# A change to a kernel

A Trainium2 kernel in raw Bass. Each change is traced through the code before it is run; then its result is given, and at the end why.

## The inputs

From the reference program:

~~~python
kernel_name = 'mk_decoder_preln_d4_seqx_r4_42b31f'
~~~

The reference program's inputs, by name, type and shape:

~~~text
x: float32 [8, 256, 256]
ctx_1024: float32 [8, 256, 256]
L0_attn_Wq: float32 [16, 16]
L0_attn_Wk: float32 [16, 16]
L0_attn_Wv: float32 [16, 16]
L0_xattn_Wq: float32 [256, 256]
L0_xattn_bq: float32 [256]
L0_xattn_Wk: float32 [256, 256]
L0_xattn_bk: float32 [256]
L0_xattn_Wv: float32 [256, 256]
L0_xattn_bv: float32 [256]
L0_xattn_Wo: float32 [256, 256]
L0_xattn_bo: float32 [256]
L0_ffn_w_router: float32 [8, 256]
L0_ffn_w_gate: float32 [8, 704, 256]
L0_ffn_w_up: float32 [8, 704, 256]
L0_ffn_w_down: float32 [8, 256, 704]
L1_attn_decay_logit: float32 [256]
L1_attn_W: float32 [256, 256]
L1_attn_b: float32 [256]
L1_attn_conv_w: float32 [256, 1, 5]
L1_attn_conv_b: float32 [256]
L1_xattn_Wq: float32 [16, 256, 16]
L1_xattn_Wk: float32 [16, 256, 16]
L1_xattn_Wv: float32 [16, 256, 16]
L1_xattn_Wo: float32 [256, 256]
L1_xattn_bo: float32 [256]
L1_ffn_w_router: float32 [256]
L1_ffn_W_qkv: float32 [768, 256]
L1_ffn_W_out: float32 [256, 256]
L1_ffn_g1: float32 [256]
L1_ffn_g2: float32 [256]
L1_ffn_W1: float32 [682, 256]
L1_ffn_W2: float32 [682, 256]
L1_ffn_W3: float32 [256, 682]
L2_attn_w_fc: float32 [256, 256]
L2_attn_w_proj: float32 [256, 256]
L2_attn_ln_g: float32 [256]
L2_attn_ln_b: float32 [256]
L2_xattn_wq: float32 [256, 1024]
L2_xattn_wk: float32 [256, 1024]
L2_xattn_wv: float32 [256, 1024]
L2_xattn_wo: float32 [1024, 256]
L2_xattn_bo: float32 [256]
L2_xattn_w1: float32 [256, 1024]
L2_xattn_b1: float32 [1024]
L2_xattn_w2: float32 [1024, 256]
L2_xattn_b2: float32 [256]
L2_xattn_ln1_g: float32 [256]
L2_xattn_ln1_b: float32 [256]
L2_xattn_ln2_g: float32 [256]
L2_xattn_ln2_b: float32 [256]
L2_ffn_Wg: float32 [8, 256]
L2_ffn_W1: float32 [8, 256, 1024]
L2_ffn_b1: float32 [8, 1024]
L2_ffn_W2: float32 [8, 1024, 256]
L2_ffn_b2: float32 [8, 256]
L3_attn_W_attn: float32 [256, 768]
L3_attn_b_attn: float32 [768]
L3_attn_W_proj: float32 [256, 256]
L3_attn_b_proj: float32 [256]
L3_attn_rel_pos_emb: float32 [16, 256, 16]
L3_xattn_weight: float32 [256, 128]
L3_xattn_kp_w: float32 [256, 256]
L3_xattn_kp_b: float32 [256]
L3_ffn_k0: bool [512, 1024]
L3_ffn_k1: bool [1024, 1024]
L3_ffn_k2: bool [1024, 256]
L3_ffn_s0: float32 []
L3_ffn_s1: float32 []
L3_ffn_s2: float32 []
~~~

## The kernel

This version passes the check below. Parts that the changes do not touch are left out, as marked.

~~~python
import itertools
from contextlib import ExitStack
import numpy as np
import concourse.bass as bass
from concourse import mybir
F32 = mybir.dt.float32
BF16 = mybir.dt.bfloat16
U8 = mybir.dt.uint8
I32 = mybir.dt.int32
U32 = mybir.dt.uint32
ALU = mybir.AluOpType
ACT = mybir.ActivationFunctionType
AX_X = mybir.AxisListType.X
P = 128
B, T, D = 8, 256, 256
TILES = B * T // P
DC = D // P
GROUPS = 4
# ... lines 19 to 30 left out
        self.k, self.name, self.engine, self.unit = k, name, engine, unit
        self.sem = k.ctx.enter_context(k.nc.semaphore(name))
        self.reserved = self.raised = 0
    def reserve(self, n):
        events = Events(self, self.reserved, n)
        self.reserved += n
        return events
class Events:
    def __init__(self, signal, base, n):
        self.counter, self.base, self.n = signal, base, n
# ... lines 41 to 43 left out
    def up(self):
        s = self.counter
        assert self.base <= s.raised < self.base + self.n, (s.name, s.raised, self.base, self.n)
        s.raised += 1
        s.k.last[s.engine] = (self, s.raised - self.base)
        return s.sem
# ... lines 50 to 52 left out
    def wait_ge(self, events, i=None):
        value = events.value(events.n if i is None else i)
        if value > self.seen.get(events.counter.name, 0):
            self.eng.wait_ge(events.counter.sem, value)
            self.seen[events.counter.name] = value
    def step(self, instruction):
        s = self.steps
        events = s.reserve(1)
        instruction.then_inc(events.up(), 1)
        self.wait_ge(events, 1)
# ... lines 63 to 66 left out
    def add(self, engine, banks=1, at=None):
# ... lines 68 to 93 left out
    def filled(self, u):
        return self.fill, u + 1
# ... lines 96 to 104 left out
class Core:
    def __init__(self, nc, d, ctx):
        self.nc, self.d, self.ctx = nc, d, ctx
        self.signals, self.last, self.emptied = {}, {}, [None] * 8
        self.pe, self.dve, self.act, self.pool, self.sp = (
            Queue(eng, self.counter(name + "_step", name)) for name, eng in
            (("pe", nc.tensor), ("dve", nc.vector), ("act", nc.scalar), ("pool", nc.gpsimd), ("sp", nc.sync)))
# ... lines 112 to 129 left out
        small, ones_wide = sb("small", [P, 1536]), sb("ones_wide", [P, T])
        self.small, self.ones_wide = small[:, :], ones_wide[:, :]
# ... lines 132 to 150 left out
    def counter(self, name, engine, unit=1):
        if name not in self.signals:
            self.signals[name] = Signal(self, name, engine, unit)
        return self.signals[name]
# ... lines 155 to 167 left out
def copied(k, engine, out, in_, scale=None, bias=None):
    nc = k.nc
    if engine == "act":
        if scale is None and bias is None:
            return nc.scalar.copy(out, in_)
        return nc.scalar.activation(out, in_, ACT.Identity, bias=0.0 if bias is None else bias,
                                    scale=1.0 if scale is None else scale)
# ... lines 175 to 208 left out
class Norm:
# ... lines 210 to 217 left out
        self.twice = k.slab[8][:, 656:2704].rearrange("p (i c) -> p i c", c=D)
# ... lines 219 to 250 left out
    def dve_zT(self, last):
        self.dve_z(last)
        for g in self.next("dve", last):
            self.copy_turned(g, 0)
    def copy_turned(self, g, c):
        k = self.k
        q, engine = ((k.dve, "dve"), (k.act, "act"))[c]
# ... lines 258 to 278 left out
    def act_twice(self, last):
        k = self.k
        self.act_z(last)
        if self.gain:
            for g in self.next("twice", last):
# ... lines 284 to 289 left out
                for i in range(4 * g, 4 * g + 4):
                    m = k.nc.scalar.activation(self.twice[:, i % 8, :], k.z[:, i, :], ACT.Copy,
                                               scale=k.second_scale[:, i:i + 1])
                m.then_inc(self.twice_in.up(), 1)
    def act_zT(self, last):
        for g in self.next("act", last):
            self.act_twice(g)
            self.copy_turned(g, 1)
    def pe_final(self, g):
        self.pe_zT(g - 2)
    def pe_zT(self, last):
        k, nc = self.k, self.k.nc
        for g in self.next("pe", last):
            if self.gain:
                k.pe.wait_ge(self.twice_in, g + 1)
            else:
                for mark in self.z_in(4 * g + 3):
                    k.pe.wait_ge(*mark)
            for c in range(DC):
                if k.emptied[6 + c]:
                    k.pe.wait_ge(*k.emptied[6 + c])
                k.emptied[6 + c] = (self.zT[c], g + 1)
                bank = k.psum[:, 512 * (6 + c):512 * (7 + c)]
                for j in range(4):
                    src = self.twice[:, (4 * g + j) % 8, :] if self.gain else k.z[:, 4 * g + j, :]
                    t = nc.tensor.transpose(bank[:, P * j:P * j + P], src[:, P * c:P * c + P], k.ident)
                t.then_inc(self.turned.up(), 1)
# ... lines 317 to 339 left out
        self.k, self.norm, self.row = k, norm, row
# ... lines 341 to 350 left out
        self.k, self.uses, self.norm, self.srcT, self.w, self.bias = k, uses, norm, srcT, w, bias
# ... lines 352 to 384 left out
    def __init__(self, k, uses, dst, wT, src, groups=GROUPS, bias=None):
        self.k, self.uses, self.dst, self.wT, self.src, self.groups, self.bias = k, uses, dst, wT, src, groups, bias
# ... lines 387 to 413 left out
    def __init__(self, k, uses, src, dst, tiles, scale=None, bias=None):
        self.k, self.uses, self.src, self.dst, self.scale, self.bias = k, uses, src, dst, scale, bias
# ... lines 416 to 442 left out
class Fetch:
    def __init__(self, k, *loads, gain=None, signal="weights_loaded"):
        self.k, self.list, self.gain = k, loads, gain
        self.loaded = k.loads(signal, len(loads))
    def sp(self):
        if self.gain:
            loaded, out, src = self.gain
            self.k.nc.sync.dma_start(out, src).then_inc(loaded.up(), 16)
        for out, src in self.list:
            self.k.nc.sync.dma_start(out, src).then_inc(self.loaded.up(), 16)
# ... lines 453 to 464 left out
class L0Attention(Stage):
    def __init__(self, k):
        self.k, small = k, k.small
# ... lines 468 to 472 left out
        self.fetch = Fetch(k, (self.wq, k.d["L0_attn_Wq"]), (self.wk, k.d["L0_attn_Wk"]), (self.wvT, k.d["L0_attn_WvT"]))
        self.norm = Norm(k)
# ... lines 475 to 483 left out
    def pe(self):
        k, nc, pe, use = self.k, self.k.nc, self.k.pe, self.uses
        pe.wait_ge(self.fetch.loaded)
# ... lines 487 to 508 left out
    def act(self):
# ... lines 510 to 512 left out
        self.k.nc.scalar.activation(self.s, self.s, ACT.Exp, scale=1.0 / float(D) ** 0.5).then_inc(self.exps.up(), 1)
        for g in range(GROUPS):
            self.next.norm.act_final(g)
    def dve(self):
# ... lines 517 to 537 left out
        nc.vector.tensor_tensor(s4, s4, over, ALU.subtract).then_inc(self.shifted.up(), 1)
# ... lines 539 to 559 left out
class L0Autocorrelation(Stage):
# ... lines 561 to 578 left out
        self.fetch = Fetch(k, (self.ctx, by_tile(d["ctx"])),
                           *[(w, by_chunk(d["L0_xattn_" + n])) for w, n in
                             ((self.wk, "WkT"), (self.wv, "WvT"), (self.wq, "WqT"), (self.wo, "WoT"))],
                           *[(r, d["L0_xattn_" + n]) for r, n in
                             ((self.bq, "bq"), (self.bk, "bk"), (self.bv, "bv"))],
                           (self.bo, d["L0_xattn_bo"].to_broadcast([P, D])))
        self.norm = Norm(k, turned=False)
        self.bias = Bias(k, self.norm, self.bo)
# ... lines 587 to 624 left out
    def pe(self):
        k, nc, pe, use = self.k, self.k.nc, self.k.pe, self.uses
        pe.wait_ge(k.fourier_loaded)
        pe.wait_ge(self.fetch.loaded)
# ... lines 629 to 656 left out
        self.product.norm = self.next.norm
# ... lines 658 to 675 left out
    def act(self):
# ... lines 677 to 681 left out
        nc.scalar.activation(w, corr, ACT.Exp, bias=neg, scale=1.0 / HD).then_inc(self.exps.up(), 1)
# ... lines 683 to 692 left out
    def dve(self):
# ... lines 694 to 736 left out
        for n in range(B // 2):
            b0 = 2 * n
# ... lines 739 to 750 left out
    def pool(self):
        k, nc, pool, use = self.k, self.k.nc, self.k.pool, self.uses
        pool.wait_ge(self.fetch.loaded)
# ... lines 754 to 775 left out
class Router:
    def __init__(self, k, uses, norm, fetched, tiles, capacity, renormalise):
        self.k, self.uses, self.norm, self.fetched = k, uses, norm, fetched
# ... lines 779 to 788 left out
        self.parts = k.slab[7][:, 2048:2048 + N * tiles].bitcast(BF16).rearrange("p (c n) -> p c n", c=N)
# ... lines 790 to 829 left out
    def pick_best(self, lg, one_hot, tmp, value, signal=None):
# ... lines 831 to 849 left out
        per_tile, before, place = (scratch[:, 768 + 256 * n:1024 + 256 * n] for n in range(3))
        by_expert, bank = "p (e n) -> p e n", use.bank(self.use_counts)
        dve.wait_ge(*use.filled(self.use_counts))
        dve.step(nc.vector.tensor_copy(per_tile.rearrange(by_expert, e=E),
                                       bank[:, 256:512].rearrange("p (n e) -> p e n", e=E)))
# ... lines 855 to 905 left out
        for n, part in enumerate(k.choice_parts):
# ... lines 907 to 923 left out
    def weigh(self):
        k, nc, dve = self.k, self.k.nc, self.k.dve
        ex, tmp, weights = self.cols(1680), self.cols(384), self.weights
        nc.vector.tensor_tensor(ex, self.logits, self.best[0].unsqueeze(2).to_broadcast([P, TILES, E]),
                                ALU.subtract).then_inc(self.shifted.up(), 1)
# ... lines 929 to 939 left out
        if self.capacity is not None:
            w2 = weights.rearrange("p k i -> p (k i)")
# ... lines 942 to 1006 left out
class L0Mixture(Mixture):
# ... lines 1008 to 1011 left out
        I = self.I = next(n for n in range(cols) if 2 * DC * n + tiles_of(n) * D == cols)
        MT, half = tiles_of(I), I // self.HALVES
        self.MT, self.half = MT, half
        self.wbuf = [k.arena[:, cols * n:cols * n + cols] for n in range(self.RING)]
        self.gate = [w[:, 0:DC * I].rearrange("p (c i) -> p c i", c=DC) for w in self.wbuf]
        self.up = [w[:, DC * I:2 * DC * I].rearrange("p (c i) -> p c i", c=DC) for w in self.wbuf]
# ... lines 1018 to 1029 left out
        self.fetch = Fetch(k, (k.slab[8][:, 1536:1552].rearrange("p (c e) -> p c e", c=DC),
                               by_chunk(k.d["L0_ffn_w_routerT"])))
        self.norm = Norm(k)
# ... lines 1033 to 1106 left out
    def act(self):
        k, nc, act, use = self.k, self.k.nc, self.k.act, self.uses
        self.router.act()
        for j in range(BLOCKS + 1):
# ... lines 1111 to 1121 left out
            if j:
# ... lines 1123 to 1126 left out
                nc.scalar.copy(self.y[(j - 1) % 2], use.bank(u)[:, 0:D]).then_inc(use.empties(u), 1)
# ... lines 1128 to 1183 left out
        k, nc, sp = self.k, self.k.nc, self.k.sp
# ... lines 1185 to 1193 left out
class L1Context:
    def __init__(self, k, uses):
        self.k, self.uses, s, d = k, uses, k.slab, k.d
        self.ctxT = k.arena[:, 26624:30720].rearrange("p (c t) -> p c t", c=DC)
        self.kT = s[4].rearrange("p (c t) -> p c t", c=DC)
        self.values = k.arena[:, 5 * SLAB:5 * SLAB + 6144]
        self.wq, self.wk, self.wv = (weight(s[8], 512 * n, DC, D) for n in range(3))
        self.wo, self.bo = weight(s[8], 2000, DC, D), s[8][:, 2512:2768]
        self.fetch = Fetch(k, *[(self.ctxT[:, c, :], d[f"ctxT_{c}"]) for c in range(DC)],
                           *[(w, by_chunk(d["L1_xattn_" + n])) for w, n in
                             ((self.wk, "Wk"), (self.wv, "Wv"), (self.wq, "Wq"), (self.wo, "WoT"))],
                           (self.bo, d["L1_xattn_bo"].to_broadcast([P, D])), signal="context_loaded")
# ... lines 1206 to 1211 left out
    def pool(self):
        self.k.nc.gpsimd.memset(self.values, 0.0).then_inc(self.cleared.up(), 1)
class L1Decay(Stage):
# ... lines 1215 to 1217 left out
        self.a, self.keep, self.bias = k.small[:, 0:2], k.small[:, 2:4], k.small[:, 4:6]
        self.fed, self.state, self.conv = (k.slab[n].rearrange("p (c t) -> p c t", c=DC) for n in range(3))
        self.terms = [k.slab[3][:, 1024 + 512 * n:1536 + 512 * n] for n in range(2)]
        self.fetch = Fetch(k, (self.w, by_chunk(k.d["L1_attn_WT"])), (self.cols, k.d["L1_attn_cols"]))
        self.norm = Norm(k)
# ... lines 1223 to 1232 left out
        self.factors_in = k.counter("factors_written", "dve").reserve(1)
# ... lines 1234 to 1240 left out
    def pe(self):
        k, nc, pe, use = self.k, self.k.nc, self.k.pe, self.uses
        pe.wait_ge(self.fetch.loaded)
# ... lines 1244 to 1263 left out
    def act(self):
        k, nc, act = self.k, self.k.nc, self.k.act
        act.wait_ge(self.fetch.loaded)
        nc.scalar.activation(self.a, self.cols[:, 0:2], ACT.Sigmoid).then_inc(self.decay_in.up(), 1)
        act.wait_ge(self.factors_in)
        for g in range(GROUPS):
            self.norm.act_zT(g)
            for c in range(DC):
# ... lines 1272 to 1274 left out
                nc.scalar.activation(self.fed[:, c, span], k.zT[:, c, span], ACT.Copy,
                                     scale=self.keep[:, c:c + 1]).then_inc(self.fed_in.up(), 1)
# ... lines 1277 to 1290 left out
    def dve(self):
        k, nc, dve, use = self.k, self.k.nc, self.k.dve, self.uses
        dve.wait_ge(self.fetch.loaded)
        nc.vector.tensor_tensor(self.bias, self.cols[:, 2:4], self.cols[:, 4:6], ALU.add)
        dve.wait_ge(self.decay_in)
        nc.vector.tensor_scalar(self.keep, self.a, -1.0, 1.0, ALU.mult, ALU.add).then_inc(self.factors_in.up(), 1)
# ... lines 1297 to 1344 left out
        self.k, self.uses, self.dst, self.w, self.src = k, uses, dst, w, src
# ... lines 1346 to 1377 left out
    def __init__(self, k, uses, dst, wT, src, groups=GROUPS, bias=None):
        self.k, self.uses, self.dst, self.wT, self.src, self.groups, self.bias = k, uses, dst, wT, src, groups, bias
# ... lines 1380 to 1398 left out
class Attention:
    def __init__(self, k, uses, work, q, kT, v, out, scores, turned, positions=None):
        self.k, self.uses, self.work, self.q, self.kT, self.v, self.out = k, uses, work, q, kT, v, out
# ... lines 1402 to 1502 left out
    def act_exp(self, h):
# ... lines 1504 to 1513 left out
        for i, (head, s, p, c, at) in enumerate(in_order):
            e = nc.scalar.activation(buf[:, at:at + L], src[:, at:at + L], ACT.Exp, bias=self.minus_top(h)[:, i:i + 1],
                                     scale=1.0, accum_out=self.sums(n)[:, head:head + 1])
# ... lines 1517 to 1573 left out
class L1Attention(Stage):
# ... lines 1575 to 1578 left out
        self.fetch = context.fetch
        self.norm = Norm(k)
        self.bias = Bias(k, self.norm, context.bo)
# ... lines 1582 to 1587 left out
        self.before = context.done() + self.queries.done(GROUPS - 1)
    def pe(self):
        self.k.pe.wait_ge(self.fetch.loaded)
# ... lines 1591 to 1594 left out
        self.product.norm = self.next.norm
# ... lines 1596 to 1614 left out
class L1MixtureOfDepths(Stage):
# ... lines 1616 to 1619 left out
        MT = self.tiles = tiles_of(dff)
# ... lines 1621 to 1635 left out
        self.w1, self.w2 = (weight(s[7], DC * dff * n, DC, dff) for n in range(2))
# ... lines 1637 to 1639 left out
        self.fetch = Fetch(k, *[(w, qkv[:, :, D * n:D * n + D]) for n, w in enumerate((self.wq, self.wk, self.wv))],
                           *[(w, by_chunk(d["L1_ffn_" + n])) for w, n in
                             ((self.wout, "W_outT"), (self.w1, "W1T"), (self.w2, "W2T"), (self.w3, "W3T"))],
                           (self.before_pair, d["before_pair"]), (self.cols, d["L1_ffn_cols"]))
# ... lines 1644 to 1672 left out
    def pe(self):
        k, nc, pe, use, at = self.k, self.k.nc, self.k.pe, self.uses, self
        pe.wait_ge(self.fetch.loaded)
# ... lines 1676 to 1709 left out
        for g in range(2):
            for mark in self.turn2.done(g):
                pe.wait_ge(*mark)
            for m, u in enumerate(self.gu[g]):
                M, bank = min(P, self.dff - P * m), use.take(u)
                for n, w in enumerate((self.w1, self.w2)):
# ... lines 1716 to 1737 left out
    def act(self):
        k, nc, act, use = self.k, self.k.nc, self.k.act, self.uses
        act.wait_ge(self.fetch.loaded)
        for g, u in enumerate(self.rows_use):
            self.norm.act_zT(g)
            act.wait_ge(*use.filled(u))
            nc.scalar.copy(self.score_rows[:, 512 * g:512 * g + 512], use.bank(u)).then_inc(use.empties(u), 1)
        for g, u in enumerate(self.place_use):
            act.wait_ge(*use.filled(u))
            nc.scalar.copy(self.place[:, 512 * g:512 * g + 512], use.bank(u)).then_inc(use.empties(u), 1)
# ... lines 1748 to 1773 left out
    def dve(self):
        k, nc, dve, use = self.k, self.k.nc, self.k.dve, self.uses
        dve.wait_ge(self.fetch.loaded)
        self.norm.dve_zT(GROUPS - 1)
# ... lines 1778 to 1810 left out
        for n, u in enumerate(self.out_use):
            bs = slice(2 * n, 2 * n + 2)
# ... lines 1813 to 1845 left out
    def pool(self):
        k, nc, pool = self.k, self.k.nc, self.k.pool
        nc.gpsimd.memset(self.values, 0.0).then_inc(self.cleared.up(), 1)
# ... lines 1849 to 1860 left out
class L2Attention(Stage):
    QH, S = 4, 1024
    def __init__(self, k):
# ... lines 1864 to 1867 left out
        self.values = s[7][:, 2048:4096].rearrange("p (n m e) -> p n m e", n=2, m=MT)
# ... lines 1869 to 1891 left out
    def pe_score(self, v):
        k, nc, pe, use = self.k, self.k.nc, self.k.pe, self.uses
        g, pair, half = self.units[v]
        self.norm.pe_zT(min(GROUPS - 1, (v + 1) // 2))
        for mark in self.norm.zT_in(g):
            pe.wait_ge(*mark)
        for j in range(self.MT // 2):
            m, us = self.MT // 2 * half + j, self.score_use[v][2 * j:2 * j + 2]
            banks = [use.take(u) for u in us]
            for n, u in enumerate(us):
                rows = slice(64 * n, 64 * n + 64)
                nc.tensor.matmul(banks[n], self.keys[rows, n, P * m:P * m + P], k.zT[rows, pair, 512 * g:512 * g + 512],
                                 start=True, stop=True).then_inc(use.fills(u), 1)
    def pe_total(self, v):
# ... lines 1906 to 1909 left out
        for j in range(self.MT // 2):
            m = self.MT // 2 * half + j
            pe.wait_ge(self.squared, self.MT * v + 2 * j + 2)
            for head in range(2):
                cols = slice(64 * head, 64 * head + 64)
                mm = nc.tensor.matmul(bank[cols, :], self.values[:, head, m, cols], self.weights[v % 3][:, 2 * j + head, :],
# ... lines 1916 to 1925 left out
    def pe(self):
        self.k.pe.wait_ge(self.fetch.loaded)
# ... lines 1928 to 1932 left out
    def act(self):
        k, nc, act, use = self.k, self.k.nc, self.k.act, self.uses
        for v in range(len(self.units) + 1):
            if v < len(self.units):
                self.norm.act_zT(min(GROUPS - 1, (v + 1) // 2))
# ... lines 1938 to 1941 left out
            if v and v % 2 == 0:
# ... lines 1943 to 1946 left out
                nc.scalar.copy(self.outT[n % 4], use.bank(u)).then_inc(use.empties(u), 1)
                if n % 2:
                    self.next.norm.act_final(n // 2)
    def dve(self):
        k, nc, dve, use = self.k, self.k.nc, self.k.dve, self.uses
        for v in range(len(self.units) + 1):
            if v < len(self.units):
                self.norm.dve_zT(min(GROUPS - 1, (v + 1) // 2))
# ... lines 1955 to 1983 left out
class L2Cosine(Stage):
    HEAD = 64
    def __init__(self, k):
# ... lines 1987 to 1992 left out
        self.w1, self.w2 = weight(s[4], 0, DC, INNER), weight(s[4], 2048, MT, D)
        cols = s[8][:, 0:16]
        self.bo, self.b2, self.block = s[8][:, 16:272], s[8][:, 272:528], s[8][:, 528:656]
        self.ctx = s[1].rearrange("p (i c) -> p i c", i=TILES)
        g1, b1n, g2, b2n = (cols[:, 2 * n:2 * n + 2] for n in range(4))
        self.b1 = cols[:, 8:16]
        self.gain_in = k.loads("gain_loaded", 1)
        self.fetch = Fetch(k, (self.ctx, by_tile(d["ctx"])),
                           *[(w, by_chunk(d["L2_xattn_" + n])) for w, n in
                             ((self.wk, "wk"), (self.wv, "wv"), (self.wq, "wq"), (self.wo, "wo"))],
                           *[(w, d["L2_xattn_" + n].to_broadcast([P, D])) for w, n in ((self.bo, "bo"), (self.b2, "b2"))],
# ... lines 2004 to 2018 left out
        self.ctx_turn = Turn(k, u, self.normed, self.cT, TILES, scale=g1, bias=b1n)
        self.k_use, self.v_use, self.q_use, self.kv_use, self.qT_use, self.oT_use = [], [], [], [], [], []
        self.wo_use, self.turn_use, self.h_use, self.out_use = [], [], [], []
# ... lines 2022 to 2029 left out
        self.again = Turn(k, u, k.z, k.zT, 0, scale=g2, bias=b2n)
# ... lines 2031 to 2042 left out
        for g in range(GROUPS + 1):
            if g < GROUPS:
                if g == 1:
                    self.again.add()
                self.h_use.append([u.add("act") for _ in range(MT)])
# ... lines 2048 to 2074 left out
    def pe(self):
        k, nc, pe, use, MT = self.k, self.k.nc, self.k.pe, self.uses, self.MT
        pe.wait_ge(self.gain_in)
        pe.wait_ge(self.fetch.loaded)
        for g in range(GROUPS):
            self.ctx_turn.pe(g, (self.ctx_normed, 4 * g + 4))
        self.norm.pe_zT(GROUPS - 1)
# ... lines 2082 to 2126 left out
        for g in range(GROUPS + 1):
            if g < GROUPS:
# ... lines 2129 to 2132 left out
                for m, u in enumerate(self.h_use[g]):
                    products(nc, use.take(u), [(self.w1[:, c, P * m:P * m + P], k.zT[:, c, 512 * g:512 * g + 512])
                                               for c in range(DC)]).then_inc(use.fills(u), 1)
            if g:
                f = g - 1
                pe.wait_ge(*use.emptied(self.h_use[f][-1]))
                for n, u in enumerate(self.out_use[f]):
                    bank = use.take(u)
                    for j in range(2):
                        at = P * (2 * n + j)
                        mm = products(nc, bank[:, D * j:D * j + D],
                                      [(self.hid[f % 2][:, m, at:at + P], self.w2[:, m, :]) for m in range(MT)])
# ... lines 2145 to 2153 left out
    def act_context(self, b):
        k, act, use = self.k, self.k.act, self.uses
        for a in range(2):
# ... lines 2157 to 2161 left out
            k.nc.scalar.copy(self.vv[b % 2][:, a, :], use.bank(self.v_use[i])).then_inc(use.empties(self.v_use[i]), 1)
# ... lines 2163 to 2165 left out
    def act(self):
        k, nc, act, use = self.k, self.k.nc, self.k.act, self.uses
        act.wait_ge(self.gain_in)
        act.wait_ge(self.fetch.loaded)
        for g in range(GROUPS):
            self.ctx_turn.act(g)
        self.norm.act_zT(GROUPS - 1)
# ... lines 2173 to 2176 left out
        for b in range(B):
            for n, u in enumerate(self.qT_use[b]):
# ... lines 2179 to 2181 left out
                nc.scalar.copy(self.qT[:, 2 * n:2 * n + 2, :],
# ... lines 2183 to 2185 left out
            for n, u in enumerate(self.oT_use[b]):
# ... lines 2187 to 2189 left out
                nc.scalar.copy(self.oT[:, 2 * n:2 * n + 2, :],
# ... lines 2191 to 2196 left out
        for g in range(GROUPS + 1):
            if g < GROUPS:
                if g == 1:
                    self.again.act(GROUPS - 1)
                for m, u in enumerate(self.h_use[g]):
# ... lines 2202 to 2204 left out
                    nc.scalar.activation(self.hid[g % 2][:, m, :], use.bank(u), ACT.Gelu,
                                         bias=self.b1[:, m:m + 1]).then_inc(use.empties(u), 1)
            if g:
                self.next.norm.act_final(g - 1)
    def inv(self, r):
        return self.k.small[:, 16 * (r % 4):16 * (r % 4) + 16]
# ... lines 2211 to 2236 left out
    def dve(self):
        k, nc, dve, use = self.k, self.k.nc, self.k.dve, self.uses
        dve.wait_ge(self.gain_in)
        dve.wait_ge(self.fetch.loaded)
# ... lines 2241 to 2249 left out
        self.norm.dve_zT(GROUPS - 1)
# ... lines 2251 to 2289 left out
    def pool_bias(self, to, row, g, biased):
        at = to[:, 4 * g:4 * g + 4, :]
# ... lines 2292 to 2297 left out
    def pool(self):
# ... lines 2299 to 2303 left out
        pool.wait_ge(self.fetch.loaded)
# ... lines 2305 to 2307 left out
        for b in range(B):
# ... lines 2309 to 2313 left out
            if b % 2:
# ... lines 2315 to 2320 left out
                self.pool_bias(k.x, self.b2, g, self.x_biased)
        for f in range(GROUPS):
            self.next.norm.pool_final(f)
    def sp(self):
        k, sp = self.k, self.k.sp
        for w, src in ((self.w1, k.d["L2_xattn_w1"]), (self.w2, k.d["L2_xattn_w2"])):
# ... lines 2327 to 2329 left out
class L2Mixture(Mixture):
    def __init__(self, k):
        self.k, s, d = k, k.slab, k.d
        F = d["L2_ffn_W1"].shape[2]
        MT = self.MT = F // P
        RT = self.RT = tiles_of(CAPACITY)
        self.half = CAPACITY // 2
        self.w1 = [weight(s[n], 0, DC, F) for n in (0, 1)]
        self.w2 = [weight(s[n], 2048, MT, D) for n in (0, 1)]
# ... lines 2339 to 2343 left out
        self.b1_flat, self.b1 = k.small[:, 0:E * MT], k.small[:, 0:E * MT].rearrange("p (e m) -> p e m", e=E)
        self.b2_flat = k.arena[:, 4 * SLAB + 2 * 4352:4 * SLAB + 2 * 4352 + E * D]
        self.b2 = self.b2_flat.rearrange("p (e n) -> p e n", e=E)
# ... lines 2347 to 2349 left out
        self.router = Router(k, u, self.norm, self.fetch.loaded, E * RT, CAPACITY, False)
        self.turn_use, self.h_use, self.y_use = [[u.add("dve", 2), u.add("act", 2)]], [], []
        for e in range(E):
            self.h_use.append([[u.add("act") for _ in range(MT)] for _ in range(2)])
# ... lines 2354 to 2373 left out
    def empty_turn(self, e, engine):
        k, use = self.k, self.uses
        q, c = (k.dve, 0) if engine == "dve" else (k.act, 1)
        if e < E:
            u = self.turn_use[e][c]
            q.wait_ge(*use.filled(u))
            if e >= 2:
                q.wait_ge(*use.filled(self.h_use[e - 2][1][-1]))
            copied(k, engine, self.rowsT[e % 2][:, c, :], use.bank(u)[:, 0:CAPACITY]).then_inc(use.empties(u), 1)
    def pe(self):
# ... lines 2384 to 2386 left out
        for e in range(E):
            w1, w2 = self.w1[e % 2], self.w2[e % 2]
# ... lines 2389 to 2391 left out
            for half in range(2):
                span = slice(self.half * half, self.half * half + self.half)
                for m, u in enumerate(self.h_use[e][half]):
                    products(nc, use.take(u)[:, 0:self.half], [(w1[:, c, P * m:P * m + P], self.rowsT[e % 2][:, c, span])
                                                               for c in range(DC)]).then_inc(use.fills(u), 1)
            self.pe_turn(e + 1)
            pe.wait_ge(*use.emptied(self.h_use[e][1][-1]))
            for a, u in enumerate(self.y_use[e]):
                n = self.count(a)
                products(nc, use.take(u)[0:n, 0:D], [(self.hid[e % 2][:, m, P * a:P * a + n], w2[:, m, :])
                                                     for m in range(MT)]).then_inc(use.fills(u), 1)
        self.finals("pe")
    def act(self):
# ... lines 2405 to 2408 left out
        for e in range(E):
            for half in range(2):
                span = slice(self.half * half, self.half * half + self.half)
                for m, u in enumerate(self.h_use[e][half]):
# ... lines 2413 to 2415 left out
                    nc.scalar.activation(self.hid[e % 2][:, m, span], use.bank(u)[:, 0:self.half], ACT.Gelu,
                                         bias=self.b1[:, e, m:m + 1]).then_inc(use.empties(u), 1)
            self.empty_turn(e + 1, "act")
        self.finals("act")
    def dve(self):
# ... lines 2421 to 2424 left out
        for e in range(E):
            self.empty_turn(e + 1, "dve")
            for a, u in enumerate(self.y_use[e]):
# ... lines 2428 to 2431 left out
                nc.vector.tensor_tensor(self.y[e % 2][0:n, a, :], use.bank(u)[0:n, 0:D], self.b2[0:n, e, :],
# ... lines 2433 to 2457 left out
    def sp(self):
# ... lines 2459 to 2462 left out
        for e in range(E):
            if e >= 2:
                sp.wait_ge(*self.uses.filled(self.y_use[e - 2][-1]))
            nc.sync.dma_start(self.w1[e % 2], by_chunk(k.d["L2_ffn_W1"][e])).then_inc(self.ring[e % 2].up(), 16)
            nc.sync.dma_start(self.w2[e % 2], by_chunk(k.d["L2_ffn_W2"][e])).then_inc(self.ring[e % 2].up(), 16)
        self.sp_combine(k.l2_out)
class L3Attention(Stage):
    HG, SLOTS = 8, 4
    def __init__(self, k):
        self.k, s, d = k, k.slab, k.d
        self.w, self.wo = weight(s[0], 1024, DC, 3 * D), weight(k.small, 512, DC, D)
# ... lines 2474 to 2478 left out
        self.bq, self.cols = k.small[:, 1408:1412], cols
        self.values = k.arena[:, 4 * SLAB:4 * SLAB + 6144]
# ... lines 2481 to 2491 left out
        v = self.values.rearrange("p (x n e) -> p x n e", n=3, e=HD)
# ... lines 2493 to 2517 left out
    def pe(self):
        k, nc, pe, use = self.k, self.k.nc, self.k.pe, self.uses
        pe.wait_ge(self.fetch.loaded)
        for g in range(GROUPS):
            self.norm.pe_zT(g)
            self.keys.pe(g, self.norm.zT_in(g))
        pe.wait_ge(self.rel_loaded)
        for n, (b, a, c) in enumerate(self.areas):
# ... lines 2526 to 2528 left out
            for s, u in enumerate(self.area_use[n]):
                strip = slice(32 * s, 32 * s + 32)
# ... lines 2531 to 2540 left out
    def projected(self, engine):
        q = self.k.dve if engine == "dve" else self.k.act
        head, use = (self.norm.dve_zT if engine == "dve" else self.norm.act_zT), self.uses
        q.wait_ge(self.fetch.loaded)
# ... lines 2545 to 2572 left out
    def pool(self):
        k, nc, pool = self.k, self.k.nc, self.k.pool
        pool.wait_ge(self.fetch.loaded)
# ... lines 2576 to 2578 left out
        nc.gpsimd.memset(self.values, 0.0).then_inc(self.cleared.up(), 1)
# ... lines 2580 to 2605 left out
class L3Convolution(Stage):
    def __init__(self, k):
# ... lines 2608 to 2612 left out
        self.mean = k.small[:, 0:16].rearrange("p (c b) -> p c b", c=DC)
# ... lines 2614 to 2619 left out
        self.tf_use, self.gain_use = u.add("dve"), [u.add("dve") for _ in range(B // 2)]
# ... lines 2621 to 2628 left out
    def pe(self):
        k, nc, pe, use = self.k, self.k.nc, self.k.pe, self.uses
        pe.wait_ge(k.fourier_loaded)
        pe.wait_ge(self.fetch.loaded)
# ... lines 2633 to 2638 left out
        for n, u in enumerate(self.gain_use):
# ... lines 2640 to 2646 left out
        for n in range(B // 2):
# ... lines 2648 to 2653 left out
            pe.wait_ge(self.terms_in, n + 1)
            for a, u in enumerate(self.out_use[n]):
                products(nc, use.take(u), [(k.inverse[:, inv, P * a:P * a + P], t[:, j])
                                           for j, inv in ((0, 0), (1, 2), (2, 3))]).then_inc(use.fills(u), 1)
# ... lines 2658 to 2663 stand in the diff
        k, nc, dve, use = self.k, self.k.nc, self.k.dve, self.uses
        dve.wait_ge(self.fetch.loaded)
        dve.step(nc.vector.reduce_sum(self.mean, self.ctxT.rearrange("p c (b t) -> p c b t", b=B), AX_X))
        nc.vector.tensor_scalar(self.mean, self.mean, 1.0 / T, None, ALU.mult).then_inc(self.meant.up(), 1)
# ... lines 2668 to 2671 left out
        for n, u in enumerate(self.gain_use):
# ... lines 2673 to 2675 left out
        dve.wait_ge(*use.emptied(self.gain_use[-1]))
        x_half = k.x[:, :, :].rearrange("p (b a) c -> p a b c", a=2)
        for n in range(B // 2):
# ... lines 2679 to 2693 left out
                nc.vector.tensor_tensor(o, use.bank(u).rearrange("p (b n) -> p b n", b=2), self.gain[:, b:b + 2, :],
                                        ALU.mult).then_inc(use.empties(u), 1)
                dve.wait_ge(*use.emptied(u))
                m = nc.vector.tensor_tensor(x_half[:, a, b:b + 2, :], x_half[:, a, b:b + 2, :], o, ALU.add)
# ... lines 2698 to 2707 stand in the diff
        self.k, s, d = k, k.slab, k.d
        F = d["L3_ffn_k1"].shape[0]
        MT = self.MT = F // P
# ... lines 2711 to 2717 stand in the diff
        self.z_parts = [[bf16(s[7][:, 1536 * g + 512 * n:1536 * g + 512 * n + 512], DC, 512) for n in range(3)]
                        for g in range(2)]
        h1 = k.arena[:, 2 * SLAB:5 * SLAB]
        self.h_parts = [[bf16(h1[:, 6144 * g + 2048 * n:6144 * g + 2048 * n + 2048], MT, 512) for n in range(3)]
                        for g in range(2)]
        z_flat = k.z[:, :, :].rearrange("p i c -> p (i c)")
        self.h2 = [a.rearrange("p (m t) -> p m t", m=MT) for a in (s[5], z_flat)]
# ... lines 2725 to 2731 stand in the diff
        for g in range(GROUPS):
            if g + 1 < GROUPS:
                self.h_use.append([u.add("act") for _ in range(MT)])
# ... lines 2735 to 2744 stand in the diff
                                        for n, m in (("z", DC), ("h", MT)))
        self.z_third, self.h_third = ([k.counter(f"{n}_third_parts_by_{e}", e).reserve(m * GROUPS // 2) for e in ("pool", "dve")]
                                      for n, m in (("z", DC), ("h", MT)))
    def z_last(self, g, c):
        return self.z_third[c], g + 1
    def h_last(self, g, m):
        return self.h_third[m % 2], self.MT // 2 * g + m // 2 + 1
    def exact_free(self, g, m):
        if m >= 4:
# ... lines 2754 to 2760 stand in the diff
        for c in range(DC):
            pe.wait_ge(*self.z_last(g, c))
        for m, u in enumerate(self.h_use[g]):
            products(nc, use.take(u), [(self.w0[:, c, P * m:P * m + P], p[:, c, :])
# ... lines 2765 to 2776 stand in the diff
            for m, u in enumerate(self.second_use[g]):
                bank = use.take(u)
                for c in range(MT):
                    pe.wait_ge(self.h_first, MT * g + c + 1)
                    pe.wait_ge(self.h_second, MT * g + c + 1)
                    pe.wait_ge(*self.h_last(g, c))
                    for n, p in enumerate(self.h_parts[g % 2]):
                        mm = nc.tensor.matmul(bank, self.w1[:, c, P * m:P * m + P], p[:, c, :],
                                              start=(c == 0 and n == 0), stop=(c == MT - 1 and n == 2))
                mm.then_inc(use.fills(u), 1)
            for n, u in enumerate(self.third_use[g]):
                bank = use.take(u)
                for j in range(2):
                    at = P * (2 * n + j)
                    for m in range(MT):
                        pe.wait_ge(*use.emptied(self.second_use[g][m]))
                        mm = nc.tensor.matmul(bank[:, D * j:D * j + D], self.h2[g % 2][:, m, at:at + P], self.w2[:, m, :],
                                              start=(m == 0), stop=(m == MT - 1))
                mm.then_inc(use.fills(u), 1)
    def act_split_z(self, g):
        k, act, use = self.k, self.k.act, self.uses
        for c in range(DC):
# ... lines 2799 to 2805 stand in the diff
            act.wait_ge(*use.filled(u))
            for mark in self.exact_free(g, m):
                act.wait_ge(*mark)
            k.nc.scalar.activation(self.exact[m % 4], use.bank(u), ACT.Relu,
                                   scale=self.twice[:, 0:1]).then_inc(use.empties(u), 1)
            act.wait_ge(*use.emptied(u))
# ... lines 2812 to 2828 stand in the diff
            if g + 2 < GROUPS:
                self.act_split_z(g + 2)
            for m, u in enumerate(self.second_use[g]):
                act.wait_ge(*use.filled(u))
                if g >= 2:
                    act.wait_ge(*use.filled(self.third_use[g - 2][-1]))
                nc.scalar.activation(self.h2[g % 2][:, m, :], use.bank(u), ACT.Relu,
                                     scale=self.twice[:, 1:2]).then_inc(use.empties(u), 1)
# ... lines 2837 to 2846 stand in the diff
            dve.step(nc.vector.tensor_tensor(x, x, parts[0], ALU.subtract))
            nc.vector.tensor_copy(parts[1], x).then_inc(self.z_second.up(), 1)
            if c:
                dve.wait_ge(self.z_second, DC * g + c + 1)
                nc.vector.tensor_tensor(parts[2], x, parts[1], ALU.subtract).then_inc(self.z_third[1].up(), 1)
    def dve_first(self, g):
        k, nc, dve, use, MT = self.k, self.k.nc, self.k.dve, self.uses, self.MT
        for m in range(MT):
            x, parts = self.exact[m % 4], [p[:, m, :] for p in self.h_parts[g % 2]]
            dve.wait_ge(self.h_first, MT * g + m + 1)
            dve.step(nc.vector.tensor_tensor(x, x, parts[0], ALU.subtract))
            nc.vector.tensor_copy(parts[1], x).then_inc(self.h_second.up(), 1)
            if m % 2:
                dve.wait_ge(self.h_second, MT * g + m + 1)
# ... lines 2861 to 2877 stand in the diff
            if g + 2 < GROUPS:
                self.dve_split_z(g + 2)
            for n, u in enumerate(self.third_use[g]):
                xs = k.x[:, 4 * g + 2 * n:4 * g + 2 * n + 2, :]
# ... lines 2882 to 2897 stand in the diff
                nc.gpsimd.tensor_tensor(parts[2], self.exact[m % 4], parts[1], ALU.subtract).then_inc(self.h_third[0].up(), 1)
    def sp(self):
        for g in range(GROUPS):
# ... lines 2901 to 2948 left out
def layouts(inputs):
# ... lines 2950 to 2968 left out
    sin_half = sin.copy()
# ... lines 2970 to 2972 left out
    plus, minus = icos.copy(), -icos
# ... lines 2974 to 3021 left out
    for w in ("wq", "wk", "wv", "wo", "w1", "w2"):
        o["L2_xattn_" + w] = a["L2_xattn_" + w]
    for w in ("bo", "b2"):
        o["L2_xattn_" + w] = a["L2_xattn_" + w][None]
    o["L2_xattn_cols"] = np.concatenate([columns(a["L2_xattn_" + n]) for n in
                                         ("ln1_g", "ln1_b", "ln2_g", "ln2_b", "b1")], 1)
# ... lines 3028 to 3043 left out
    for n in range(3):
        o[f"L3_ffn_k{n}"] = a[f"L3_ffn_k{n}"]
        o[f"L3_ffn_s{n}"] = a[f"L3_ffn_s{n}"].reshape(1, 1)
# ... lines 3047 to 3058 left out
~~~

## The check

Each version is built for the chip and then run in the instruction-level simulator with its race detector on. The run must end, and the outputs must be finite and agree with the reference within bounds. A version can fail by a data race, a semaphore race, a deadlock, NaN or inf, wrong values, a read of memory that it has not written, or a refusal by the build. The simulator fills memory that was never written with NaN and refuses most reads of bytes that still belong to an earlier tile.

## Change 1, to the kernel above

~~~diff
--- before.py
+++ after.py
@@ -2658,6 +2658,7 @@
             self.next.norm.pe_final(n)
     def act(self):
         self.norm.act_z(GROUPS - 1)
+        self.next.act_signs()
         for n in range(GROUPS):
             self.next.norm.act_final(n)
     def dve(self):
@@ -2698,10 +2699,10 @@
             m.then_inc(self.added.up(), 1)
             self.next.norm.dve_final(n, (self.added, n + 1))
     def pool(self):
+        self.next.pool_signs()
         for n in range(GROUPS):
             self.next.norm.pool_final(n)
     def sp(self):
-        self.k.sp.wait_ge(*self.uses.filled(self.gain_use[-1]))
         self.next.fetch.sp()
 class BinaryFeedForward(Stage):
     def __init__(self, k):
@@ -2711,7 +2712,8 @@
         def bf16(slab, chunks, cols):
             return slab[:, 0:chunks * cols // 2].bitcast(BF16).rearrange("p (c n) -> p c n", c=chunks)
         self.w0, self.w1, self.w2 = bf16(s[0], DC, F), bf16(s[1], MT, F), weight(s[0], 1024, MT, D)
-        bits = s[6].bitcast(U8)
+        self.w0_minus = bf16(s[0][:, 3072:4096], DC, F)
+        bits = s[2].bitcast(U8)
         self.b0 = bits[:, 0:2 * DC * F].rearrange("p (c n) -> p c n", c=2 * DC)
         self.b1 = bits[:, 4096:4096 + MT * F].rearrange("p (c n) -> p c n", c=MT)
         self.b2 = bits[:, 12288:12288 + MT * D].rearrange("p (c n) -> p c n", c=MT)
@@ -2725,7 +2727,7 @@
         self.exact = [s[n][:, a:a + 512] for n in (0, 7) for a in (3072, 3584)]
         self.factors, self.twice = k.small[:, 0:3], k.small[:, 3:6]
         self.fetch = Fetch(k, *[(w, by_chunk(d["L3_ffn_" + n])) for w, n in ((self.b0, "k0"), (self.b1, "k1"), (self.b2, "k2"))],
-                           *[(self.factors[:, n:n + 1], d[f"L3_ffn_s{n}"].to_broadcast([P, 1])) for n in range(3)])
+                           *[(self.factors[:, n:n + 1], d[f"L3_ffn_s{n}"].to_broadcast([P, 1])) for n in range(3)], signal="signs_loaded")
         self.norm = Norm(k)
         u = self.uses = Uses(k)
         self.h_use, self.second_use, self.third_use = [[u.add("act") for _ in range(MT)]], [], []
@@ -2735,10 +2737,10 @@
             self.second_use.append([u.add("act") for _ in range(MT)])
             self.third_use.append([u.add("dve") for _ in range(2)])
         u.close()
-        self.w0_in = k.counter("first_signs", "dve").reserve(1)
-        self.w1_in = {e: k.counter("second_signs_by_" + e, e).reserve(MT // 2) for e in ("act", "pool")}
-        self.w2_in = k.counter("third_signs", "dve").reserve(1)
-        self.factors_in = k.counter("factors_written", "dve").reserve(1)
+        self.w0_in = k.counter("first_signs", "pool").reserve(1)
+        self.w1_in = k.counter("second_signs", "act").reserve(MT)
+        self.w2_in = k.counter("third_signs", "pool").reserve(1)
+        self.factors_in = k.counter("factors_written_by_pool", "pool").reserve(1)
         self.z_exact = k.counter("z_copied", "dve").reserve(DC * GROUPS)
         self.z_first, self.h_first = (k.counter(n + "_first_parts", "act").reserve(m * GROUPS) for n, m in (("z", DC), ("h", MT)))
         self.z_second, self.h_second = (k.counter(n + "_second_parts", "dve").reserve(m * GROUPS)
@@ -2754,7 +2756,9 @@
             return [self.h_last(g, m - 4)]
         if m < DC:
             return [self.z_last(g, m)]
-        return [self.h_last(g - 1, m + 4)] if g else []
+        return [self.h_last(g - 1, m + 4)] if g else [self.z_last(1, m - DC)]
+    def z_exact_at(self, g, c):
+        return self.exact[DC + c if g == 1 else c]
     def pe_first(self, g):
         k, nc, pe, use = self.k, self.k.nc, self.k.pe, self.uses
         pe.wait_ge(self.z_second, DC * g + DC)
@@ -2765,12 +2769,11 @@
                                        for c in range(DC) for p in self.z_parts[g % 2]]).then_inc(use.fills(u), 1)
     def pe(self):
         k, nc, pe, use, MT = self.k, self.k.nc, self.k.pe, self.uses, self.MT
-        self.norm.pe_zT(GROUPS - 1)
         pe.wait_ge(self.w0_in)
         self.pe_first(0)
+        self.norm.pe_zT(GROUPS - 1)
         pe.wait_ge(self.w2_in)
-        for w1_in in self.w1_in.values():
-            pe.wait_ge(w1_in)
+        pe.wait_ge(self.w1_in)
         for g in range(GROUPS):
             if g + 1 < GROUPS:
                 self.pe_first(g + 1)
@@ -2799,7 +2802,7 @@
             act.wait_ge(self.z_exact, DC * g + c + 1)
             if g >= 2:
                 act.wait_ge(*use.filled(self.h_use[g - 2][-1]))
-            k.nc.scalar.copy(self.z_parts[g % 2][0][:, c, :], self.exact[c]).then_inc(self.z_first.up(), 1)
+            k.nc.scalar.copy(self.z_parts[g % 2][0][:, c, :], self.z_exact_at(g, c)).then_inc(self.z_first.up(), 1)
     def act_first(self, g):
         k, act, use = self.k, self.k.act, self.uses
         for m, u in enumerate(self.h_use[g]):
@@ -2812,17 +2815,20 @@
             if g >= 2:
                 act.wait_ge(*use.filled(self.second_use[g - 2][-1]))
             k.nc.scalar.copy(self.h_parts[g % 2][0][:, m, :], self.exact[m % 4]).then_inc(self.h_first.up(), 1)
+    def act_signs(self):
+        k, MT = self.k, self.MT
+        k.act.wait_ge(self.fetch.loaded)
+        for c in range(MT):
+            k.nc.scalar.activation(self.w1[:, c, :], self.b1[:, c, :], ACT.Copy, scale=2.0,
+                                   bias=-1.0).then_inc(self.w1_in.up(), 1)
     def act(self):
         k, nc, act, use, MT = self.k, self.k.nc, self.k.act, self.uses, self.MT
-        act.wait_ge(self.fetch.loaded)
-        for c in range(0, MT, 2):
-            nc.scalar.activation(self.w1[:, c, :], self.b1[:, c, :], ACT.Copy, scale=2.0,
-                                 bias=-1.0).then_inc(self.w1_in["act"].up(), 1)
+        self.norm.act_zT(0)
+        self.act_split_z(0)
+        self.norm.act_zT(GROUPS - 1)
+        self.act_split_z(1)
         act.wait_ge(self.factors_in)
-        self.norm.act_zT(GROUPS - 1)
-        self.act_split_z(0)
         self.act_first(0)
-        self.act_split_z(1)
         for g in range(GROUPS):
             if g + 1 < GROUPS:
                 self.act_first(g + 1)
@@ -2837,10 +2843,10 @@
     def dve_split_z(self, g):
         k, nc, dve, use = self.k, self.k.nc, self.k.dve, self.uses
         for c in range(DC):
-            x, parts = self.exact[c], [p[:, c, :] for p in self.z_parts[g % 2]]
+            x, parts = self.z_exact_at(g, c), [p[:, c, :] for p in self.z_parts[g % 2]]
             for mark in self.norm.zT_in(g):
                 dve.wait_ge(*mark)
-            if g:
+            if g > 1:
                 dve.wait_ge(*self.h_last(g - 1, 4 + c))
             nc.vector.tensor_copy(x, k.zT[:, c, 512 * g:512 * g + 512]).then_inc(self.z_exact.up(), 1)
             dve.wait_ge(self.z_first, DC * g + c + 1)
@@ -2861,17 +2867,11 @@
                 nc.vector.tensor_tensor(parts[2], x, parts[1], ALU.subtract).then_inc(self.h_third[1].up(), 1)
     def dve(self):
         k, nc, dve, use = self.k, self.k.nc, self.k.dve, self.uses
-        dve.wait_ge(self.fetch.loaded)
-        nc.vector.tensor_tensor(self.w0, self.b0[:, 0:DC, :], self.b0[:, DC:2 * DC, :],
-                                ALU.subtract).then_inc(self.w0_in.up(), 1)
-        nc.vector.tensor_scalar(self.twice[:, 0:1], self.factors[:, 0:1], 4.0, None, ALU.mult)
-        nc.vector.tensor_scalar(self.twice[:, 1:3], self.factors[:, 1:3], 2.0, None,
-                                ALU.mult).then_inc(self.factors_in.up(), 1)
+        self.norm.dve_zT(0)
+        self.dve_split_z(0)
         self.norm.dve_zT(GROUPS - 1)
-        self.dve_split_z(0)
+        self.dve_split_z(1)
         self.dve_first(0)
-        self.dve_split_z(1)
-        nc.vector.tensor_scalar(self.w2, self.b2, 2.0, -1.0, ALU.mult, ALU.add).then_inc(self.w2_in.up(), 1)
         for g in range(GROUPS):
             if g + 1 < GROUPS:
                 self.dve_first(g + 1)
@@ -2882,16 +2882,28 @@
                 dve.wait_ge(*use.filled(u))
                 nc.vector.scalar_tensor_tensor(xs, use.bank(u).rearrange("p (a c) -> p a c", a=2), self.factors[:, 2:3], xs,
                                                ALU.mult, ALU.add).then_inc(use.empties(u), 1)
+    def pool_signs(self):
+        k, nc, MT = self.k, self.k.nc, self.MT
+        k.pool.wait_ge(self.fetch.loaded)
+        for part, to in ((0, self.w0), (DC, self.w0_minus)):
+            w0_part = nc.gpsimd.tensor_scalar(to, self.b0[:, part:part + DC, :], 1.0, None, ALU.mult)
+        k.pool.step(w0_part)
+        nc.gpsimd.tensor_tensor(self.w0, self.w0, self.w0_minus, ALU.subtract).then_inc(self.w0_in.up(), 1)
+        nc.gpsimd.tensor_scalar(self.twice[:, 0:1], self.factors[:, 0:1], 4.0, None, ALU.mult)
+        nc.gpsimd.tensor_scalar(self.twice[:, 1:3], self.factors[:, 1:3], 2.0, None,
+                                ALU.mult).then_inc(self.factors_in.up(), 1)
+        nc.gpsimd.tensor_scalar(self.w2, self.b2, 2.0, -1.0, ALU.mult, ALU.add).then_inc(self.w2_in.up(), 1)
+    def pool_split_z(self, g):
+        k = self.k
+        parts = [p[:, 0, :] for p in self.z_parts[g % 2]]
+        k.pool.wait_ge(self.z_second, DC * g + 1)
+        k.nc.gpsimd.tensor_tensor(parts[2], self.z_exact_at(g, 0), parts[1], ALU.subtract).then_inc(self.z_third[0].up(), 1)
     def pool(self):
         k, nc, pool, MT = self.k, self.k.nc, self.k.pool, self.MT
-        pool.wait_ge(self.fetch.loaded)
-        for c in range(1, MT, 2):
-            nc.gpsimd.tensor_scalar(self.w1[:, c, :], self.b1[:, c, :], 2.0, -1.0, ALU.mult,
-                                    ALU.add).then_inc(self.w1_in["pool"].up(), 1)
-        for g in range(GROUPS):
-            parts = [p[:, 0, :] for p in self.z_parts[g % 2]]
-            pool.wait_ge(self.z_second, DC * g + 1)
-            nc.gpsimd.tensor_tensor(parts[2], self.exact[0], parts[1], ALU.subtract).then_inc(self.z_third[0].up(), 1)
+        self.pool_split_z(0)
+        for g in range(GROUPS):
+            if g != 1:
+                self.pool_split_z(max(g, 1))
             for m in range(0, MT, 2):
                 parts = [p[:, m, :] for p in self.h_parts[g % 2]]
                 pool.wait_ge(self.h_second, MT * g + m + 1)
~~~

### Trace

1. The diff, in order.
- Conv `act`: adds `self.next.act_signs()` after `act_z`.
- Conv `pool`: adds `pool_signs()` first. Conv `sp`: drops the wait on `filled(self.gain_use[-1])`, so the next fetch is free.
- BinaryFeedForward init: new `w0_minus` at s[0] 3072:4096; the sign bits move from s[6] to s[2]; the fetch signal becomes "signs_loaded".
- Semaphores `w0_in`, `w1_in`, `w2_in` and `factors_in` move to pool or act counters.
- `exact_free` gains `z_last(1, m - DC)`; `z_exact_at` puts group 1 in exact[2], exact[3].
- `pe`: `pe_first(0)` now precedes `pe_zT(GROUPS - 1)`.
- `act`, `dve`: group 0 split first, then all transposes, then group 1 split, then the first product's work.
- `pool`: signs on Pool, `pool_split_z` in a new order.

2. Sizes. `h_parts` takes 2048 columns of bf16 pairs = MT*512/2, so MT = 8 and F = 1024. `w0` is DC*F/2 = 1024 columns, s[0] 0:1024; `w2` is 1024:3072; `w0_minus` is 3072:4096, which equals exact[0] and exact[1]. Bits: 4096 + 8192 + 2048 bytes = 14336 bytes, or 3584 words of s[2]. The views fit.

3. Counters. `w1_in` reserves MT = 8, and `act_signs` raises once for each of c = 0..7. `w0_in`, `w2_in` and `factors_in` are raised once each on Pool. `z_third[0]`: `pool_split_z(0)`, then g=0 gives max(0,1)=1, g=1 skips, then 2 and 3: four raises, in order, and each waits for z_second of 1, 3, 5, 7. The counts agree.

4. Pool operand legality. `tensor_scalar` and `tensor_tensor` on Pool read and write only slab and small, which are SBUF. The Trainium skill's GPSIMD page warns that consecutive Pool instructions do not order its cores against each other, but each core keeps its own partitions here, and `k.pool.step(w0_part)` waits for the second cast. The first cast writes `w0`, which the subtract reads at the same partitions. Whether one completion covers the earlier cast for the detector rests on lines not printed as a rule; per core the order stands.

5. Does the removed SP wait guard anything besides s[6]? The fetch list ends with `(self.factors[:, n:n + 1], d[...].to_broadcast([P, 1])) for n in range(3)`, and `self.factors, self.twice = k.small[:, 0:3], k.small[:, 3:6]`. In L3Convolution, `self.mean = k.small[:, 0:16].rearrange("p (c b) -> p c b", c=DC)`, 2*8 = 16 columns. So factors are columns 0, 1, 2 of `mean`, and `twice` is columns 3, 4, 5.

6. Order of these accesses after the change. SP reaches `self.next.fetch.sp()` with no wait in this stage and issues six DMAs, the last three into small 0, 1, 2. DVE waits only for its own `self.fetch.loaded`, then runs `reduce_sum(self.mean, ...)` and `tensor_scalar(self.mean, self.mean, 1.0 / T, ...)` with `self.meant.up()`. No SP instruction waits on `meant` or on any product of the mean, and no printed DVE line before the mean waits on "signs_loaded". The two writes to small 0:3 are therefore unordered.

7. Could an earlier SP wait order them? Whatever precedes on SP belongs to an earlier stage; the mean is written in this one, after its stage's own load, so an earlier wait cannot cover it. In the old code `filled(gain_use[-1])` came after the products fed by the mean, which ordered the factor loads behind it. That edge is gone. The skill's DMA page makes a semaphore wait the ordering a kernel author has, and none stands between these two writes.

8. Pool makes it a second time: `pool_signs` waits `self.fetch.loaded` alone, then writes `self.twice[:, 0:1]` and `[:, 1:3]`, small 3:6, while DVE's mean is written there and consumed later. Again nothing orders Pool behind `meant` or `gain_use`.

9. `w0_minus` against exact[0]: DVE's `tensor_copy(x, k.zT...)` in `dve_split_z(0)` waits `norm.zT_in(0)`, not `w0_in`. In conv, Pool runs its signs before `pool_final`, which may feed the norm; those lines are left out, so this one stays open.

10. Does the new PE order progress? Conv's `pe_final(n)` runs `pe_zT(n - 2)`, so at n = 3 groups 0 and 1 are turned; groups 2 and 3 remain. `pe_first(0)` takes 8 one-bank uses, `for m, u in enumerate(self.h_use[g])`, and PSUM has 8 banks. The uses are emptied by `act_first(0)`. ACT now runs `act_zT(GROUPS - 1)` and `act_split_z(1)` before that, and `act_zT` reaches g = 2, whose turn is in the PE's later `pe_zT(GROUPS - 1)`. That turn writes banks 6 and 7 after `pe.wait_ge(*k.emptied[6 + c])`.

11. If the eight uses cover banks 6 and 7, the turn waits for `act_first(0)`; if they cover only six banks, the seventh take waits for it. ACT waits for the turn either way. The bank assignment in `Uses` is left out, but both placements close a cycle, so a hang lies behind as well, in the next stage.

12. `exact` reuse. Group 1 in exact[2], exact[3]: `act_first(0)` at m = 2, 3 waits `z_last(1, 0)` and `z_last(1, 1)`, so the reuse is guarded. `dve_split_z(2)` waits `h_last(1, 4 + c)` and uses exact[c]: also guarded.

13. Weighing. The clash over small 0:6 in the convolution stage is unordered on every schedule and its accesses run before the feed-forward stage's stall in steps 10 and 11. The detector should meet the SP loads (or Pool's `twice`) against DVE's `mean` first. The forecast is a data race, with the deadlock as the next candidate.

Verdict before the run: it fails with a data race (chance of passing: 4 in 100).

### Result

The version failed with a data race.

~~~text
RaceCondition: Single-core race (core 0)
WRITE(small) without proper synchronization with prior op WRITE(small) which is DVE instruction #2022, but this WRITE is only synchronized with DVE instructions through #2021. The current op is SDMA packets on HWDGE queue of SP (qSPDynamicHW) engines 0,1,2,3,4,5,6,7,8,9,10,11,12,13,14,15 (#215 on engine 0).
Prior Instruction I-17928 : DVE TensorReduce wait:S[weights_loaded]>=704 out=[dt.float32@small_set:[[1536, 128], [1, 16]]] in=[dt.float32@arena_set+24576:[[35840, 128], [256, 16], [1, 256]]] op=AluOpType.add axis=AxisListType.X  update:S[dve_step]++1
Current Instruction I-18105 :  SP DMACopy out=[dt.float32@small_set:[[1536, 128], [1, 1]]] in=[dt.float32@L3_ffn_s0_in_set:[[0, 128], [1, 1]]] queue=qSPDynamicHW mode=Copy oob_is_err=True cce_op=AluOpType.bypass single_packet=False ant_dge_precooked=True  update:S[signs_loaded]+=16
~~~

## Trying a fix

Steps 5 to 8 found it. I-17928, DVE #2022, is `reduce_sum` into `mean`, small 0:16; I-18105 is SP's load of `L3_ffn_s0` into column 0, synchronized only through #2021. Without the `gain_use` wait, the factor loads, and Pool's `twice`, lack an order behind the mean's readers.

~~~diff
--- before.py
+++ after.py
@@ -2705,4 +2705,6 @@
     def sp(self):
         self.next.fetch.sp()
+        self.k.sp.wait_ge(*self.uses.filled(self.gain_use[-1]))
+        self.next.factor_fetch.sp()
 class BinaryFeedForward(Stage):
     def __init__(self, k):
@@ -2728,5 +2730,7 @@
         self.factors, self.twice = k.small[:, 0:3], k.small[:, 3:6]
         self.fetch = Fetch(k, *[(w, by_chunk(d["L3_ffn_" + n])) for w, n in ((self.b0, "k0"), (self.b1, "k1"), (self.b2, "k2"))],
-                           *[(self.factors[:, n:n + 1], d[f"L3_ffn_s{n}"].to_broadcast([P, 1])) for n in range(3)], signal="signs_loaded")
+                           signal="signs_loaded")
+        self.factor_fetch = Fetch(k, *[(self.factors[:, n:n + 1], d[f"L3_ffn_s{n}"].to_broadcast([P, 1])) for n in range(3)],
+                                  signal="factors_loaded")
         self.norm = Norm(k)
         u = self.uses = Uses(k)
@@ -2755,5 +2759,5 @@
         if m >= 4:
             return [self.h_last(g, m - 4)]
-        if m < DC:
+        if m < DC and g != 1:
             return [self.z_last(g, m)]
         return [self.h_last(g - 1, m + 4)] if g else [self.z_last(1, m - DC)]
@@ -2770,7 +2774,7 @@
     def pe(self):
         k, nc, pe, use, MT = self.k, self.k.nc, self.k.pe, self.uses, self.MT
+        self.norm.pe_zT(GROUPS - 1)
         pe.wait_ge(self.w0_in)
         self.pe_first(0)
-        self.norm.pe_zT(GROUPS - 1)
         pe.wait_ge(self.w2_in)
         pe.wait_ge(self.w1_in)
@@ -2869,4 +2873,5 @@
         k, nc, dve, use = self.k, self.k.nc, self.k.dve, self.uses
         self.norm.dve_zT(0)
+        dve.wait_ge(self.w0_in)
         self.dve_split_z(0)
         self.norm.dve_zT(GROUPS - 1)
@@ -2890,4 +2895,5 @@
         k.pool.step(w0_part)
         nc.gpsimd.tensor_tensor(self.w0, self.w0, self.w0_minus, ALU.subtract).then_inc(self.w0_in.up(), 1)
+        k.pool.wait_ge(self.factor_fetch.loaded)
         nc.gpsimd.tensor_scalar(self.twice[:, 0:1], self.factors[:, 0:1], 4.0, None, ALU.mult)
         nc.gpsimd.tensor_scalar(self.twice[:, 1:3], self.factors[:, 1:3], 2.0, None,
~~~

Sign loads stay early; only factors, then Pool's `twice`, wait for `gain_use`. Turning all groups before `pe_first(0)` breaks the cycle of steps 10 and 11. `exact_free(1, 0)` and `(1, 1)` now wait for `h_last(0, 4)` and `h_last(0, 5)`, the last users of exact[0:2], which step 12 overlooked. DVE's `w0_in` wait protects `w0_minus`. Left-out uses of slabs 0 to 2 in the convolution remain the chief risk; passing is likelier than not. Chance of passing: 70 in 100.

The patched version passed the check.

The pass bears out the forecast; the patched version was not run on a chip. The patch cures the clash by ordering the factor loads. It gives up their early start and `pe_first(0)` before the last transposes, which that hunk takes back. The sign loads, ACT's signs and Pool's signs for `w0` stay early. The statement that only the factors and Pool's `twice` wait for `gain_use` is too narrow: the `w2` signs and the convolution's `pool_final` calls follow Pool's new wait in program order, so they wait as well. No hunk was tested alone, so the hang and the `exact` race were not shown by a run. DVE's wait on `w0_in` may be more order than needed: that rests on left-out lines.

## Why change 1 failed

A DMA's write and a DVE write of the same bytes need an ordering edge; the message itself applies that rule. Before the change, `self.k.sp.wait_ge(*self.uses.filled(self.gain_use[-1]))` gave the edge: the loads came behind the products fed by the mean. The lines in which the PE waits for and reads the mean are left out, so that part rests on the runs that passed with this wait.

On a chip the harm is real in kind: the DMA page of the Trainium skill makes a semaphore wait the ordering a kernel author has, and none stands here. A factor landing between the reduce and its readers corrupts the mean, and a mean written later overwrites the factors. Which occurs is not run.

The trace in hindsight. The forecast was right, by the right cause: steps 5 to 7 decided it with the overlap and the missing SP wait. Step 8's second pair is real as well, and the patched version orders it through Pool's wait on `factor_fetch.loaded`.

Step 4's "each core keeps its own partitions here" is sound. Step 9 stays open, resting on unprinted lines; the patched version adds a DVE wait on `w0_in` there.

Step 11's "both placements close a cycle" argues both cases because the bank assignment is left out. The failing order was never run past the race, so the hang stays an inference; the patched version does not have that order.

Step 12 is incomplete. In `act_first(1)` at m = 0 and 1, `exact_free` returned only `z_last(1, m)`, which now concerns exact[2] and exact[3]. The change also drops the wait on `h_last(0, 4 + c)` from `dve_split_z(1)`, so no printed line held ACT's write to exact[0] and exact[1] behind the last readers of group 0's m = 4 and 5. With `if m < DC and g != 1:` ACT waits for `h_last(0, m + 4)`. The failing run did not reach this fault.

To carry over. When a change removes a wait so that the next stage's loads or constants start early, list every destination of those loads and constants, small scratch columns included, against what the current stage still writes and reads there.
